# A change to a kernel

A Trainium2 kernel in raw Bass. Each change is traced through the code before it is run; then its result is given, and at the end why.

## The inputs

From the reference program:

~~~python
kernel_name = 'mk_sandwich_d2_jaxref_r8_48b1c0'
~~~

The reference program's inputs, by name, type and shape:

~~~text
L0_attn_x: float32 [2, 1024, 128]
L0_attn_mem: float32 [64, 128]
L0_attn_wq: float32 [128, 128]
L0_attn_wk: float32 [128, 128]
L0_attn_wv: float32 [128, 128]
L0_attn_wo: float32 [128, 128]
L0_attn_w1: float32 [512, 128]
L0_attn_b1: float32 [512]
L0_attn_w2: float32 [128, 512]
L0_attn_b2: float32 [128]
L0_attn_lin1: float32 [128, 128]
L0_attn_lin2: float32 [128, 128]
L0_attn_alpha: float32 []
L0_attn_theta: float32 []
L0_ffn_router_w: float32 [8, 128]
L0_ffn_Wg: float32 [8, 352, 128]
L0_ffn_Wu: float32 [8, 352, 128]
L0_ffn_Wd: float32 [8, 128, 352]
L1_attn_Wd_q_w: float32 [128, 64]
L1_attn_Wd_q_b: float32 [64]
L1_attn_Wu_q_w: float32 [64, 128]
L1_attn_Wu_q_b: float32 [128]
L1_attn_Wq_r_w: float32 [64, 128]
L1_attn_Wq_r_b: float32 [128]
L1_attn_Wk_r_w: float32 [128, 128]
L1_attn_Wk_r_b: float32 [128]
L1_attn_Wd_kv_w: float32 [128, 64]
L1_attn_Wd_kv_b: float32 [64]
L1_attn_Wu_k_w: float32 [64, 128]
L1_attn_Wu_k_b: float32 [128]
L1_attn_Wu_v_w: float32 [64, 128]
L1_attn_Wu_v_b: float32 [128]
L1_attn_Wo_w: float32 [128, 128]
L1_attn_Wo_b: float32 [128]
L1_ffn_W_r: float32 [128, 128]
L1_ffn_W_k: float32 [128, 128]
L1_ffn_W_v: float32 [128, 128]
L1_ffn_mu_r: float32 [128]
L1_ffn_mu_k: float32 [128]
~~~

## The kernel

This version passes the check below. Parts that the changes do not touch are left out, as marked.

~~~python
from contextlib import ExitStack
import numpy as np
import concourse.bass as bass
from concourse import mybir
F32 = mybir.dt.float32
BF16 = mybir.dt.bfloat16
U32 = mybir.dt.uint32
ALU = mybir.AluOpType
ACT = mybir.ActivationFunctionType
AX = mybir.AxisListType
P = 128
B, S, D = 2, 1024, 128
# ... lines 13 to 16 left out
TOK = B * S
TT = TOK // P
# ... lines 19 to 21 left out
KW = P + WIN
PADC = P * (T0 + 1)
E, TOPK, I = 8, 2, 352
# ... lines 25 to 30 stand in the diff
          ("w1T", HID), ("w2", HID), ("w2T", HID)]
PACK_B = [("lin1T", D), ("lin2T", D), ("routerT", E), ("expert_no", E),
          ("WgT", E * I), ("WuT", E * I), ("WdT", E * I // P * D)]
# ... lines 34 to 43 left out
class Count:
    def __init__(self, sem):
        self.sem, self.n = sem, 0
    def add(self, ins):
        self.n += 1
        ins.then_inc(self.sem, 1)
        return self.n
def build(nc, packA, packB, packC, x_in, mem, out):
# ... lines 52 to 55 left out
    with ctx:
        def sb(name, shape, dt=F32, c=ctx):
            return c.enter_context(nc.sbuf_tensor(name, shape, dt))
        def sem(name):
            return ctx.enter_context(nc.semaphore(name))
# ... lines 61 to 63 left out
        def w(name):
            for off, t in held:
                if name in off:
                    a, n = off[name]
                    return t[:, a:a + n]
        ident = w("ident")
        idb = sb("idb", [P, P], BF16)
        X = sb("X", [P, TT, D])
        Y = sb("Y", [P, TT, D])
        stats, mv = sb("y_stats", [P, TT, 6]), sb("y_mv", [P, TT, 2])
        epsc = sb("epsc", [P, 1])
        ps = ctx.enter_context(nc.psum_tensor("ps", [P, 8, NB], F32))
        loaded_a, loaded_b, loaded_c, loaded_x = sem("loaded_a"), sem("loaded_b"), sem("loaded_c"), sem("loaded_x")
        y_summed, y_stats_done = sem("y_summed"), sem("y_stats_done")
        norm_sems = {n: sem("rn_" + n) for n in NORM_SEMS}
        def y_statistics(k):
            return RowStatistics(stats, mv, y_summed, y_stats_done, TT * k)
        first_layer(nc, sem, w, ident, idb, ps, X, Y, y_statistics(0), epsc, WA, WB, packA, packB, x_in, mem,
                    loaded_a, loaded_b, loaded_x)
# ... lines 83 to 95 stand in the diff
    for t in range(tiles):
        dve.wait_ge(chain.sem, last - tiles + 1 + t)
        n = chain.add(dve.bn_aggr(mv[:, t, :], stats[:, t, :]))
    return n
class RowStatistics:
    def __init__(self, stats, mv, summed, done, base):
        self.stats, self.mv, self.summed, self.done, self.base = stats, mv, summed, done, base
# ... lines 103 to 110 left out
    def block(self, dve, src, j):
        self.sums(dve, src, j)
        self.results(dve, j)
    def wait_all(self, dve):
# ... lines 115 to 225 stand in the diff
    with ExitStack() as c0:
        def sb(name, shape, dt=F32):
            return c0.enter_context(nc.sbuf_tensor(name, shape, dt))
# ... lines 229 to 233 left out
        with ExitStack() as c:
            def sbi(name, shape, dt=F32):
                return c.enter_context(nc.sbuf_tensor(name, shape, dt))
            XR = sbi("XR", [P, T0, D])
            XN = sbi("XN", [P, T0, D])
# ... lines 239 to 243 left out
            stats, mv = sbi("stats", [P, T0, 6]), sbi("mv", [P, T0, 2])
            std, rstd = sbi("std", [P, T0, 1]), sbi("rstd", [P, T0, 1])
# ... lines 246 to 261 left out
                def _(sp):
                    sp.dma_start(XR[NPM:P, 0, :], x_in[0:NPM, :]).then_inc(loaded_x, 16)
                    sp.dma_start(XR[:, 1:8, :], x_in[NPM:NPM + 7 * P, :].rearrange("(t p) d -> p t d", p=P)).then_inc(loaded_x, 16)
                    sp.dma_start(XR[0:NPM, 8, :], x_in[S - NPM:S, :]).then_inc(loaded_x, 16)
                    sp.dma_start(XR[:, 9:T0, :], x_in[S:TOK, :].rearrange("(t p) d -> p t d", p=P)).then_inc(loaded_x, 16)
                    for t, a, b in OWN:
                        sp.dma_start(XR[a:b, t, :], mem).then_inc(loaded_x, 16)
                        sp.dma_start(XN[a:b, t, :], mem).then_inc(mem_in, 16)
                    sp.dma_start(X[:, :, :], x_in.rearrange("(t p) d -> p t d", p=P)).then_inc(x_in_ready, 16)
                    sp.dma_start(WB[:, :], packB).then_inc(loaded_b, 16)
# ... lines 272 to 284 left out
                    def then(ins):
                        pool.wait_ge(cast, casts.add(ins))
# ... lines 287 to 380 left out
                    def turn(j):
                        if j >= 2:
                            pe.wait_ge(xt_ready, j - 1)
                        for t in range(4 * j, min(4 * j + 4, T0)):
                            pe.wait_ge(xn_ready, t + 1)
                            ins = pe.transpose(ps[:, j % 2, P * (t % 4):P * (t % 4 + 1)], XN[:, t, :], ident)
                        ins.then_inc(turned, 1)
# ... lines 388 to 423 left out
            SB = (0, 1)
# ... lines 425 to 595 left out
                def _(pool):
                    for g in range(T0):
                        if g:
                            pool.wait_ge(q["sums_done"], 2 * g)
                        pool.wait_ge(q["err_ready"], g + 1)
                        pool.tensor_tensor(errsum[:, :], errsum[:, :], err[:, :], ALU.add).then_inc(q["sums_done"], 1)
                        pool.wait_ge(q["dz_ready"], g + 1)
                        pool.tensor_tensor(dzsum[:, :], dzsum[:, :], dz[:, :], ALU.add).then_inc(q["sums_done"], 1)
        updated_mlp(nc, sem, w, ident, ps, XT, OT, dzsum, errsum, G1, G2, Y, y_stat, loaded_b)
def updated_mlp(nc, sem, w, ident, ps, XT, OT, dzsum, errsum, G1, G2, Y, y_stat, loaded_b):
    with ExitStack() as c:
        def sb(name, shape, dt=F32):
            return c.enter_context(nc.sbuf_tensor("um_" + name, shape, dt))
# ... lines 609 to 617 left out
        dve_done, bsum_ready, g2t_ready, g2s_ready, new_ready = (sem("um_dve_done"), sem("um_bsum_ready"),
                                                                 sem("um_g2t_ready"), sem("um_g2s_ready"), sem("um_new_ready"))
        z_ready, h_ready, swa_psum, swa_ready, mem_psum, mem_ready = (sem("um_z_ready"), sem("um_h_ready"), sem("um_swa_psum"),
                                                                      sem("um_swa_ready"), sem("um_mem_psum"), sem("um_mem_ready"))
        g_psum, tanh_ready, mg_ready, turned, y_ready = (sem("um_g_psum"), sem("um_tanh_ready"), sem("um_mg_ready"),
                                                         sem("um_turned"), sem("um_y_ready"))
        a_done = sem("um_a_done")
        NJ = TOK // NB
        cols = [SM * (j // 2) + NPM + NB * (j % 2) for j in range(NJ)]
        with nc.Block() as block:
# ... lines 628 to 722 left out
            def _(act):
                def y_of(j):
                    act.wait_ge(turned, j + 1)
                    act.activation(Y[:, 4 * j:4 * j + 4, :], ps[:, 6, :].rearrange("p (t d) -> p t d", d=D), ACT.Copy,
                                   scale=0.5).then_inc(y_ready, 1)
                act.wait_ge(new_ready, 4)
                for j in range(NJ):
# ... lines 730 to 744 left out
                    act.activation(t2[:, :], ps[:, 7, :], ACT.Tanh, scale=0.5).then_inc(tanh_ready, 1)
                y_of(NJ - 1)
                act.wait_ge(y_ready, NJ)
def wait(eng, sem, value):
# ... lines 749 to 801 stand in the diff
        comb = nc.dram_tensor("comb", [NJ, E, 4, P], F32, kind="Internal").ap()
        sg, cw, h = sb("sg", [P, 2, NB]), sb("cw", [P, 2, NB]), sb("h", [P, 2, NB])
        yT = sb("yT", [P, NB])
        ct_psum, ct_out, comb_out, cb_ready, gu_ready, silu_ready, cw_ready, mixed, h_ready, down_done, yt_out, turned, y_out = (
            sem("ex_" + n) for n in ("ct_psum ct_out comb_out cb_ready gu_ready silu_ready cw_ready mixed h_ready down_done yt_out "
                                     "turned y_out").split())
        GB, UB, YB, TB = 0, 2, 6, 7
# ... lines 809 to 821 left out
            return NC * i + (ch - 4 if ch >= 4 else ch - 2 if ch < 2 else ch - 4) + 1
# ... lines 823 to 829 stand in the diff
                    wait(pe, silu_ready, n - 1)
# ... lines 831 to 839 left out
                def turn(i):
                    wait(pe, yt_out, i + 1)
                    if isinstance(i, int) and i == 0:
                        pe.wait_ge(ct_out, 1)
                    wait(pe, y_out, i)
                    for n in range(4):
                        ins = pe.transpose(ps[:, TB, P * n:P * (n + 1)], yT[:, P * n:P * (n + 1)], ident)
                    ins.then_inc(turned, 1)
# ... lines 848 to 853 stand in the diff
                            down(i - 1, NC + ch - 2)
                        if ch == 3 and not first:
                            turn(i - 1)
# ... lines 857 to 861 left out
                    down(NJ - 1, ch)
# ... lines 863 to 868 stand in the diff
                    wait(act, down_done, NC * (i + 1))
                    wait(act, turned, i)
                    act.activation(yT[:, :], ps[:, YB, :], ACT.Copy).then_inc(yt_out, 1)
# ... lines 872 to 888 left out
                sum_out(NJ - 1)
# ... lines 890 to 895 stand in the diff
                        e, _ = owners(ch)
                        wait(pool, silu_ready, n + 1)
                        wait(pool, cb_ready, 16 * (E * i + e + 1))
                        wait(pool, h_ready, n - 1)
                        pool.tensor_tensor(cw[:, ch % 2, :], sg[:, ch % 2, :], CB[:, e, :], ALU.mult).then_inc(cw_ready, 1)
                body(0)
                with pool.Fori(1, NJ) as i:
# ... lines 903 to 908 stand in the diff
# ... lines 909 to 930 left out
                y_stat.block(dve, Y, NJ - 1)
# ... lines 932 to 937 stand in the diff
                sp.wait_ge(comb_out, 16 * NJ)
                def body(i):
                    for e in range(E):
                        wait(sp, cb_ready, 16 * (E * i + e))
                        wait(sp, h_ready, NC * (i - 1) + last_chunk(e) + 1)
                        src = comb[bass.ds(i, 1), e, :, :].rearrange("o t p -> (o t p)")
                        sp.dma_start(CB[:, e, :], src.partition_broadcast(P)).then_inc(cb_ready, 16)
# ... lines 945 to 951 stand in the diff
# ... lines 952 to 954 left out
    with ExitStack() as c0:
        def sb(name, shape, dt=F32):
            return c0.enter_context(nc.sbuf_tensor("sa_" + name, shape, dt))
        VA = sb("VA", [P, NG, KC, 4, DH1 + 1])
        ATT = sb("ATT", [P, B, KC, 4, 4 * DH1])
        parts_q = nc.dram_tensor("parts_q", [3, NG * DH1, 4 * S], BF16, kind="Internal").ap()
        parts_k = nc.dram_tensor("parts_k", [3, NG * DH1, 4 * S], BF16, kind="Internal").ap()
        QS, KS = sb("QS", [P, NQ, 4, S], BF16), sb("KS", [P, NQ, 4, S], BF16)
        rows_set, parts_out = sem("sa_rows_set"), (sem("sa_parts_out0"), sem("sa_parts_out1"))
        VG = sb("VG", [P, KC, 4, 32])
        MS = sb("MS", [P, 2, KC, KR], BF16)
# ... lines 966 to 972 left out
        def stack(sp, g):
# ... lines 974 to 976 left out
            for i in range(3):
                rows = slice(3 * DH1 * i, 3 * DH1 * (i + 1))
                q_i = parts_q[i, bass.ds(DH1 * g, DH1), :].unsqueeze(0).to_broadcast([3, DH1, 4 * S])
                for dst, src in ((QS, q_i), (KS, parts_k[:, bass.ds(DH1 * g, DH1), :])):
                    sp.dma_start(dst[rows, bass.ds(g % NQ, 1), :, :].rearrange("r o h n -> r (o h n)"), src).then_inc(stacked, 16)
# ... lines 982 to 987 stand in the diff
            SPL = sbi("SPL", [P, 2, 2, 3, NB], BF16)
            ct_psum, ct_ready, q_psum, k_psum, v_psum, q_read, k_read, v_read, dve_done = (
                sem("sp_" + n) for n in "ct_psum ct_ready q_psum k_psum v_psum q_read k_read v_read dve_done".split())
            qk_ready, first_part, rest_ready, second_part, split = (
                sem("sp_" + n) for n in "qk_ready first_part rest_ready second_part split".split())
            NJ = TOK // NB
# ... lines 994 to 999 stand in the diff
                    pool.memset(VG[:, :, :, :], 0.0).then_inc(zeroed, 1)
                    pool.memset(MS[:, :, :, :], 0.0).then_inc(zeroed, 1)
                    pool.wait_ge(zeroed, 2)
                @block.tensor
                def _(pe):
                    def down(j):
# ... lines 1006 to 1012 stand in the diff
# ... lines 1013 to 1027 left out
                def _(act):
                    def compressed(j):
# ... lines 1030 to 1036 stand in the diff
                        for k in range(2):
# ... lines 1038 to 1044 left out
                def _(dve):
                    chain = Count(dve_done)
                    def third_part(u):
# ... lines 1048 to 1053 stand in the diff
                        cos, sin = w("cos")[:, pos], w("sin")[:, pos]
                        for k, (bank, psum, read, bs) in enumerate((((1, 2, 3), q_psum, q_read, ("b_uq", "b_qr", "b_qr_sw")),
# ... lines 1056 to 1076 left out
                        for n in range(4):
                            ins = dve.tensor_tensor(VA[:, 4 * b:4 * b + 4, kc + n, :, 0:DH1],
# ... lines 1079 to 1087 left out
                def _(sp):
                    for j in range(NJ):
                        b, pos = j // 2, slice(NB * (j % 2), NB * (j % 2 + 1))
                        for k, parts in enumerate((parts_q, parts_k)):
                            sp.wait_ge(split, 2 * j + k + 1)
                            dst = parts[:, D // 4 * b:D // 4 * (b + 1), :].rearrange("i r (h n) -> (r h) i n", h=4)
                            sp.dma_start(dst[:, :, pos], SPL[:, j % 2, k, :, :]).then_inc(parts_out[j % 2], 16)
                        if j == 1:
                            sp.wait_ge(parts_out[0], 16 * 2)
                            sp.wait_ge(parts_out[1], 16 * 2)
                            sp.wait_ge(rows_set, 1 + 3)
                            stack(sp, 0)
        PR = sb("PR", [P, 2, 4, S])
        OU = sb("OU", [P, S])
        MX = sb("MX", [P, 4, KC, 2])
        NM, R1, R2 = sb("NM", [P, KC]), sb("R1", [P, KC]), sb("R2", [P, KC])
        RD = sb("RD", [P, KC, 4])
        (st_used, pv_done, s_ready, smax_done, ms_ready, vg_ready, ou_ready, turned, small_done,
         rd_ready) = (sem("sm_" + n) for n in
                              "st_used pv_done s_ready smax_done ms_ready vg_ready ou_ready turned small_done rd_ready".split())
# ... lines 1108 to 1139 left out
        with nc.Block() as block:
            @block.sync
            def _(sp):
                for k in range(2):
                    sp.wait_ge(parts_out[k], 16 * TOK // NB)
                for g in range(1, NQ):
                    sp.wait_ge(rows_set, 1 + 3 * (g + 1))
                    stack(sp, g)
                with sp.Fori(NQ, NG) as g:
                    stack(sp, g)
# ... lines 1150 to 1202 left out
                def turn(g, n):
                    wait(pe, ou_ready, 2 * g + n + 1)
                    for qt in range(4):
                        ins = pe.transpose(ps[:, PV + n, P * qt:P * (qt + 1)], OU[:, NB * n + P * qt:NB * n + P * (qt + 1)], ident)
                    ins.then_inc(turned, 1)
# ... lines 1208 to 1271 left out
            def _(dve):
# ... lines 1273 to 1316 left out
                body(NG - 1, False, True)
                for n in range(2):
                    divide(NG - 1, n)
                dve.wait_ge(rd_ready, 4 * NG)
        attT = sb("attT", [P, 2, 4, P])
        t_ready, t_out, o_ready, y_ready = sem("so_t_ready"), sem("so_t_out"), sem("so_o_ready"), sem("so_y_ready")
        with nc.Block() as block:
            @block.tensor
            def _(pe):
                for j in range(TT // 4):
# ... lines 1327 to 1337 left out
            def _(act):
                for j in range(TT // 4):
                    act.wait_ge(t_ready, j + 1)
                    wait(act, o_ready, j - 1)
                    act.activation(attT[:, j % 2, :, :], ps[:, j % 2, :].rearrange("p (t d) -> p t d", d=P), ACT.Copy).then_inc(t_out, 1)
            @block.vector
            def _(dve):
                for j in range(TT // 4):
                    dve.wait_ge(o_ready, j + 1)
                    dve.tensor_tensor(Y[:, 4 * j:4 * j + 4, :], ps[:, 2 + j % 2, :].rearrange("p (t d) -> p t d", d=D),
                                      w("b_o_row").unsqueeze(1).to_broadcast([P, 4, D]), ALU.add).then_inc(y_ready, 1)
# ... lines 1349 to 1359 stand in the diff
        r, kr, ka, o = sb("r", [P, 2, NB]), sb("kr", [P, 2, NB]), sb("ka", [P, 2, NB]), sb("o", [P, 2, NB])
        one_minus, shifted, zero, mixed = sem("cm_one_minus"), sem("cm_shifted"), sem("cm_zero"), sem("cm_mixed")
        rk_ready, r_out, k_out, ka_ready, v_ready, o_ready, turned, y_ready = (
            sem("cm_" + n) for n in "rk_ready r_out k_out ka_ready v_ready o_ready turned y_ready".split())
        with nc.Block() as block:
            @block.vector
            def _(dve):
# ... lines 1367 to 1369 left out
                def mix(j):
                    cols = slice(NB * j, NB * (j + 1))
                    for n, (mu, p, x) in enumerate((("mu_r", pr, xr), ("mu_k", pk, xk))):
# ... lines 1373 to 1378 stand in the diff
                    dve.wait_ge(k_out, j + 1)
                    wait(dve, v_ready, j - 1)
                    dve.tensor_tensor(ka[:, j % 2, :], kr[:, j % 2, :], kr[:, j % 2, :], ALU.mult).then_inc(ka_ready, 1)
# ... lines 1382 to 1386 left out
                    dve.tensor_tensor(o[:, j % 2, :], r[:, j % 2, :], ps[:, 4 + j % 2, :], ALU.mult).then_inc(o_ready, 1)
                    if j >= 2:
                        dve.wait_ge(y_ready, j - 1)
                        y_stat.block(dve, Y, j - 2)
# ... lines 1391 to 1399 stand in the diff
            @block.tensor
            def _(pe):
                def rk(j):
                    pe.wait_ge(mixed, 2 * (j + 1))
                    wait(pe, r_out, j - 1)
# ... lines 1405 to 1410 stand in the diff
                    wait(pe, y_ready, j - 1)
                    for n in range(4):
                        ins = pe.transpose(ps[:, 6 + j % 2, P * n:P * (n + 1)], o[:, j % 2, P * n:P * (n + 1)], ident)
                    ins.then_inc(turned, 1)
# ... lines 1415 to 1422 left out
                turn(NJ - 1)
            @block.scalar
            def _(act):
                def shift(j):
                    first = 1 if j % (S // NB) == 0 else 0
                    for n, dst in enumerate((pr, pk)):
                        act.activation(dst[:, NB * j + first:NB * (j + 1)], XNT[:, NB * j + first - 1:NB * (j + 1) - 1], ACT.Copy,
                                       scale=om[:, n:n + 1]).then_inc(shifted, 1)
                def y_of(j):
                    act.wait_ge(turned, j + 1)
# ... lines 1433 to 1440 stand in the diff
                    act.activation(kr[:, j % 2, :], ps[:, 2 + j % 2, :], ACT.Relu).then_inc(k_out, 1)
                    wait(act, o_ready, j - 1)
                    act.activation(r[:, j % 2, :], ps[:, j % 2, :], ACT.Sigmoid).then_inc(r_out, 1)
                    if j + 2 < NJ:
                        shift(j + 2)
# ... lines 1446 to 1452 stand in the diff
        a = np.asarray(parts[name])
# ... lines 1454 to 1456 left out
    return np.ascontiguousarray(np.concatenate(cols, axis=1))
def _layout(x):
    def col(v):
        return np.asarray(v).reshape(-1, 1)
    def rows(v, n=P):
# ... lines 1462 to 1495 left out
    cc = {
        "Wdown": np.concatenate([q["Wd_q_w"], q["Wd_kv_w"]], 1),
        "Wuq": low(q["Wu_q_w"][:, order]), "Wqr": low(q["Wq_r_w"][:, order]), "Wqr_sw": low(q["Wq_r_w"][:, pair]),
        "Wuk": high(q["Wu_k_w"][:, order]), "Wkr": q["Wk_r_w"][:, order], "Wkr_sw": q["Wk_r_w"][:, pair], "Wuv": high(q["Wu_v_w"]),
        "b_down": col(np.concatenate([q["Wd_q_b"], q["Wd_kv_b"]])), "b_uq": col(q["Wu_q_b"][order]), "b_qr": col(q["Wq_r_b"][order]),
        "b_qr_sw": col(q["Wq_r_b"][pair]), "b_uk": col(q["Wu_k_b"][order]), "b_kr": col(q["Wk_r_b"][order]), "b_kr_sw": col(q["Wk_r_b"][pair]),
# ... lines 1502 to 1527 left out
~~~

## The check

Each version is built for the chip and then run in the instruction-level simulator with its race detector on. The run must end, and the outputs must be finite and agree with the reference within bounds. A version can fail by a data race, a semaphore race, a deadlock, NaN or inf, wrong values, a read of memory that it has not written, or a refusal by the build. The simulator fills memory that was never written with NaN and refuses most reads of bytes that still belong to an earlier tile.

## Change 1, to the kernel above

~~~diff
--- before.py
+++ after.py
@@ -25,6 +25,7 @@
 NH1, DH1 = 16, 8
 DC = 64
 NB = 512
+NJT = TOK // NB
 EPS = 1e-5
 PACK_A = [("woT", D), ("wqT", D), ("wkT", D), ("wvT", D), ("ident", P), ("headmask", NH0), ("b1row", HID),
           ("b2row", D), ("alpha", 1), ("theta", 1), ("b1col", HC), ("b2col", 1), ("ones", 1), ("masks", 3 * KW), ("ones3", P),
@@ -83,13 +84,11 @@
         WC = sb("WC", [P, nC])
         held.append((offC, WC))
         XNT = sb("XNT", [P, TOK])
-        residual_norm(nc, norm_sems, ident, ps, X, Y, mv, XNT, epsc, 0)
-        experts(nc, sem, w, ident, ps, XNT, Y, y_statistics(1), loaded_b, WC, packC, loaded_c)
-        residual_norm(nc, norm_sems, ident, ps, X, Y, mv, XNT, epsc, 1)
-        second_attention(nc, sem, w, ident, idb, ps, XNT, Y, y_statistics(2), loaded_c)
-        residual_norm(nc, norm_sems, ident, ps, X, Y, mv, XNT, epsc, 2)
-        channel_mix(nc, sem, w, ident, ps, XNT, Y, y_statistics(3))
-        residual_norm(nc, norm_sems, ident, ps, X, Y, mv, None, epsc, 3, out)
+        def norm(number, c, banks, out=None):
+            return ResidualNorm(nc, c, norm_sems, ident, ps, X, Y, y_statistics(number), XNT, epsc, number, banks, out)
+        experts(nc, sem, w, ident, ps, XNT, Y, norm, y_statistics(1), loaded_b, WC, packC, loaded_c)
+        second_attention(nc, sem, w, ident, idb, ps, XNT, Y, norm, y_statistics(2), loaded_c)
+        channel_mix(nc, sem, w, ident, ps, XNT, Y, norm, y_statistics(3), out)
 def norm_statistics(dve, chain, src, tiles, stats, mv):
     for t in range(tiles):
         last = chain.add(dve.bn_stats(stats[:, t, :], src[:, t, :]))
@@ -115,111 +114,122 @@
         dve.wait_ge(self.done, self.base + TT)
 NORM_SEMS = {"std_ready": TT // 4, "factors": TT // 2, "std2_ready": TT // 4, "factors2": TT // 2, "xp_ready": TT, "x_summed": TT, "x_stats": TT,
              "x_ready": TT // 4, "xn_ready": TT - 4, "xn_last": 4, "turned": TT // 4, "evac": TT // 4, "stored": 0}
-def residual_norm(nc, sems, ident, ps, X, Y, mv, XNT, epsc, number, out=None):
-    NJ = TT // 4
-    with ExitStack() as c:
+class ResidualNorm:
+    def __init__(self, nc, c, sems, ident, ps, X, Y, y_stat, XNT, epsc, number, banks, out=None):
         def sb(name, shape, dt=F32):
             return c.enter_context(nc.sbuf_tensor("r%d_" % number + name, shape, dt))
-        std, rstd, shift = sb("std", [P, TT, 1]), sb("rstd", [P, TT, 1]), sb("shift", [P, TT, 1])
-        stats2, mv2 = sb("stats2", [P, TT, 6]), sb("mv2", [P, TT, 2])
-        std2, rstd2, shift2 = sb("std2", [P, TT, 1]), sb("rstd2", [P, TT, 1]), sb("shift2", [P, TT, 1])
-        XP = sb("XP", [P, TT, D])
-        XN = sb("XN", [P, TT, D])
-        def at_least(eng, name, value):
-            eng.wait_ge(sems[name], NORM_SEMS[name] * number + value)
-        block = c.enter_context(nc.Block())
-        four = [slice(4 * j, 4 * j + 4) for j in range(NJ)]
-        @block.vector
-        def _(dve):
-            own = RowStatistics(stats2, mv2, sems["x_summed"], sems["x_stats"], TT * number)
-            def factors(j, src, std, rstd, shift, deviation, ready):
-                at_least(dve, deviation, j + 1)
-                dve.reciprocal(rstd[:, four[j], :], std[:, four[j], :]).then_inc(sems[ready], 1)
-                at_least(dve, ready, 2 * j + 1)
-                dve.scalar_tensor_tensor(out=shift[:, four[j], :], in0=src[:, four[j], 0:1], scalar=-1.0, in1=rstd[:, four[j], :],
-                                         op0=ALU.mult, op1=ALU.mult).then_inc(sems[ready], 1)
-            def factors_y(j):
-                factors(j, mv, std, rstd, shift, "std_ready", "factors")
-            def sum_x(j):
-                for t in range(4 * j, 4 * j + 4):
-                    dve.scalar_tensor_tensor(out=XP[:, t, :], in0=Y[:, t, :], scalar=rstd[:, t, :], in1=X[:, t, :],
-                                             op0=ALU.mult, op1=ALU.add).then_inc(sems["xp_ready"], 1)
-                at_least(dve, "xp_ready", 4 * j + 4)
-                own.block(dve, XP, j)
-            def factors_x(j):
-                factors(j, mv2, std2, rstd2, shift2, "std2_ready", "factors2")
-            for j in range(NJ):
-                factors_y(j)
-            for j in range(NJ):
-                if out is None:
-                    sum_x(j)
-                    if j:
-                        factors_x(j - 1)
-                else:
-                    at_least(dve, "xp_ready", 4 * j + 4)
-                    dve.tensor_tensor(X[:, four[j], :], X[:, four[j], :], XP[:, four[j], :], ALU.add).then_inc(sems["x_ready"], 1)
-            if out is None:
-                factors_x(NJ - 1)
-                at_least(dve, "factors2", 2 * NJ)
-                for t in range(4 * (NJ - 1), TT):
-                    dve.tensor_scalar(XN[:, t, :], XP[:, t, :], rstd2[:, t, :], shift2[:, t, :], ALU.mult,
-                                      ALU.add).then_inc(sems["xn_last"], 1)
-        @block.scalar
-        def _(act):
-            def scaled(dst, src, scale, bias, ready):
-                for t in range(4 * j, 4 * j + 4):
-                    act.activation(dst[:, t, :], src[:, t, :], ACT.Identity, bias=bias[:, t, :], scale=scale[:, t, :]).then_inc(sems[ready], 1)
-            for j in range(NJ):
-                act.activation(std[:, four[j], :], mv[:, four[j], 1:2], ACT.Sqrt, bias=epsc[:, :]).then_inc(sems["std_ready"], 1)
-            if out is not None:
-                for j in range(NJ):
-                    at_least(act, "factors", 2 * j + 2)
-                    scaled(XP, Y, rstd, shift, "xp_ready")
+        self.sems, self.ident, self.ps, self.X, self.Y, self.XNT, self.epsc = sems, ident, ps, X, Y, XNT, epsc
+        self.number, self.banks, self.out, self.y_stat, self.mv = number, banks, out, y_stat, y_stat.mv
+        self.std, self.rstd, self.shift = sb("std", [P, TT, 1]), sb("rstd", [P, TT, 1]), sb("shift", [P, TT, 1])
+        self.XP = sb("XP", [P, TT, D])
+        if out is None:
+            self.mv2 = sb("mv2", [P, TT, 2])
+            self.own = RowStatistics(sb("stats2", [P, TT, 6]), self.mv2, sems["x_summed"], sems["x_stats"], TT * number)
+            self.std2, self.rstd2, self.shift2 = sb("std2", [P, TT, 1]), sb("rstd2", [P, TT, 1]), sb("shift2", [P, TT, 1])
+            self.XN = sb("XN", [P, TT, D])
+    def at_least(self, eng, name, value):
+        eng.wait_ge(self.sems[name], NORM_SEMS[name] * self.number + value)
+    def factors(self, dve, j, src, std, rstd, shift, deviation, ready):
+        g = slice(4 * j, 4 * j + 4)
+        self.at_least(dve, deviation, j + 1)
+        dve.reciprocal(rstd[:, g, :], std[:, g, :]).then_inc(self.sems[ready], 1)
+        self.at_least(dve, ready, 2 * j + 1)
+        dve.scalar_tensor_tensor(out=shift[:, g, :], in0=src[:, g, 0:1], scalar=-1.0, in1=rstd[:, g, :],
+                                 op0=ALU.mult, op1=ALU.mult).then_inc(self.sems[ready], 1)
+    def factors_y(self, dve, j):
+        self.factors(dve, j, self.mv, self.std, self.rstd, self.shift, "std_ready", "factors")
+    def factors_x(self, dve, j):
+        self.factors(dve, j, self.mv2, self.std2, self.rstd2, self.shift2, "std2_ready", "factors2")
+    def sum_x(self, dve, j):
+        for t in range(4 * j, 4 * j + 4):
+            dve.scalar_tensor_tensor(out=self.XP[:, t, :], in0=self.Y[:, t, :], scalar=self.rstd[:, t, :], in1=self.X[:, t, :],
+                                     op0=ALU.mult, op1=ALU.add).then_inc(self.sems["xp_ready"], 1)
+        self.at_least(dve, "xp_ready", 4 * j + 4)
+        self.own.block(dve, self.XP, j)
+    def vector(self, dve):
+        for j in range(NJT):
+            self.factors_y(dve, j)
+        for j in range(NJT):
+            self.sum_x(dve, j)
+            if j:
+                self.factors_x(dve, j - 1)
+        self.factors_x(dve, NJT - 1)
+        self.at_least(dve, "factors2", 2 * NJT)
+        for t in range(TT - 4, TT):
+            dve.tensor_scalar(self.XN[:, t, :], self.XP[:, t, :], self.rstd2[:, t, :], self.shift2[:, t, :], ALU.mult,
+                              ALU.add).then_inc(self.sems["xn_last"], 1)
+    def deviation_y(self, act, j):
+        g = slice(4 * j, 4 * j + 4)
+        act.wait_ge(self.y_stat.done, self.y_stat.base + 4 * j + 4)
+        act.activation(self.std[:, g, :], self.mv[:, g, 1:2], ACT.Sqrt, bias=self.epsc[:, :]).then_inc(self.sems["std_ready"], 1)
+    def deviation_x(self, act, j):
+        g = slice(4 * j, 4 * j + 4)
+        self.at_least(act, "x_stats", 4 * j + 4)
+        act.activation(self.std2[:, g, :], self.mv2[:, g, 1:2], ACT.Sqrt, bias=self.epsc[:, :]).then_inc(self.sems["std2_ready"], 1)
+    def scaled(self, act, j, dst, src, scale, bias, ready):
+        for t in range(4 * j, 4 * j + 4):
+            act.activation(dst[:, t, :], src[:, t, :], ACT.Identity, bias=bias[:, t, :], scale=scale[:, t, :]).then_inc(self.sems[ready], 1)
+    def xnt_of(self, act, j):
+        self.at_least(act, "turned", j + 1)
+        act.activation(self.XNT[:, NB * j:NB * (j + 1)], self.ps[:, self.banks[j], :], ACT.Copy).then_inc(self.sems["evac"], 1)
+    def scalar(self, act, after):
+        for j in range(NJT):
+            self.deviation_y(act, j)
+        self.deviation_x(act, 0)
+        for j in range(NJT):
+            if j + 1 < NJT:
+                self.deviation_x(act, j + 1)
+                self.at_least(act, "factors2", 2 * j + 2)
+                self.scaled(act, j, self.XN, self.XP, self.rstd2, self.shift2, "xn_ready")
+            if j:
+                self.xnt_of(act, j - 1)
+                after(j - 1)
+        self.xnt_of(act, NJT - 1)
+        after(NJT - 1)
+    def gpsimd(self, pool):
+        for j in range(NJT):
+            g = slice(4 * j, 4 * j + 4)
+            self.at_least(pool, "factors", 2 * j + 2)
+            self.at_least(pool, "xp_ready", 4 * j + 4)
+            pool.tensor_tensor(self.X[:, g, :], self.XP[:, g, :], self.shift[:, g, :].to_broadcast([P, 4, D]),
+                               ALU.add).then_inc(self.sems["x_ready"], 1)
+        self.at_least(pool, "x_ready", NJT)
+    def turn(self, pe, j):
+        for n in range(4):
+            t = 4 * j + n
+            if j < NJT - 1:
+                self.at_least(pe, "xn_ready", t + 1)
             else:
-                def deviation(j):
-                    at_least(act, "x_stats", 4 * j + 4)
-                    act.activation(std2[:, four[j], :], mv2[:, four[j], 1:2], ACT.Sqrt, bias=epsc[:, :]).then_inc(sems["std2_ready"], 1)
-                deviation(0)
-                for j in range(NJ):
-                    if j + 1 < NJ:
-                        deviation(j + 1)
-                    if j + 1 < NJ:
-                        at_least(act, "factors2", 2 * j + 2)
-                        scaled(XN, XP, rstd2, shift2, "xn_ready")
-                    if j:
-                        at_least(act, "turned", j)
-                        act.activation(XNT[:, NB * (j - 1):NB * j], ps[:, j - 1, :], ACT.Copy).then_inc(sems["evac"], 1)
-                at_least(act, "turned", NJ)
-                act.activation(XNT[:, NB * (NJ - 1):NB * NJ], ps[:, NJ - 1, :], ACT.Copy).then_inc(sems["evac"], 1)
-                at_least(act, "evac", NJ)
-        @block.gpsimd
-        def _(pool):
-            if out is None:
-                for j in range(NJ):
-                    at_least(pool, "factors", 2 * j + 2)
-                    at_least(pool, "xp_ready", 4 * j + 4)
-                    pool.tensor_tensor(X[:, four[j], :], XP[:, four[j], :], shift[:, four[j], :].to_broadcast([P, 4, D]),
-                                       ALU.add).then_inc(sems["x_ready"], 1)
-                at_least(pool, "x_ready", NJ)
-        @block.tensor
-        def _(pe):
-            if out is None:
-                for t in range(TT):
-                    if t < TT - 4:
-                        at_least(pe, "xn_ready", t + 1)
-                    else:
-                        at_least(pe, "xn_last", t + 1 - (TT - 4))
-                    ins = pe.transpose(ps[:, t // 4, P * (t % 4):P * (t % 4 + 1)], XN[:, t, :], ident)
-                    if t % 4 == 3:
-                        ins.then_inc(sems["turned"], 1)
-        @block.sync
-        def _(sp):
-            if out is not None:
-                rows = out.rearrange("(t p) d -> p t d", p=P)
-                for j in range(NJ):
-                    at_least(sp, "x_ready", j + 1)
-                    sp.dma_start(rows[:, four[j], :], X[:, four[j], :]).then_inc(sems["stored"], 16)
-                at_least(sp, "stored", 16 * NJ)
+                self.at_least(pe, "xn_last", n + 1)
+            ins = pe.transpose(self.ps[:, self.banks[j], P * n:P * (n + 1)], self.XN[:, t, :], self.ident)
+        ins.then_inc(self.sems["turned"], 1)
+    def last_scalar(self, act):
+        for j in range(NJT):
+            self.deviation_y(act, j)
+        for j in range(NJT // 2):
+            self.at_least(act, "factors", 2 * j + 2)
+            self.scaled(act, j, self.XP, self.Y, self.rstd, self.shift, "xp_ready")
+    def last_vector(self, dve):
+        for j in range(NJT):
+            self.factors_y(dve, j)
+        for j in range(NJT // 2):
+            for t in range(TT // 2 + 4 * j, TT // 2 + 4 * j + 4):
+                self.at_least(dve, "factors", 2 * (t // 4) + 2)
+                dve.tensor_scalar(self.XP[:, t, :], self.Y[:, t, :], self.rstd[:, t, :], self.shift[:, t, :], ALU.mult,
+                                  ALU.add).then_inc(self.sems["xn_ready"], 1)
+            self.last_sum(dve, j, "xp_ready", 4 * j + 4)
+        for j in range(NJT // 2):
+            self.last_sum(dve, NJT // 2 + j, "xn_ready", 4 * j + 4)
+    def last_sum(self, dve, j, name, count):
+        g = slice(4 * j, 4 * j + 4)
+        self.at_least(dve, name, count)
+        dve.tensor_tensor(self.X[:, g, :], self.X[:, g, :], self.XP[:, g, :], ALU.add).then_inc(self.sems["x_ready"], 1)
+    def store(self, sp):
+        rows = self.out.rearrange("(t p) d -> p t d", p=P)
+        for j in range(NJT):
+            self.at_least(sp, "x_ready", j + 1)
+            sp.dma_start(rows[:, 4 * j:4 * j + 4, :], self.X[:, 4 * j:4 * j + 4, :]).then_inc(self.sems["stored"], 16)
+        self.at_least(sp, "stored", 16 * NJT)
 def first_layer(nc, sem, w, ident, idb, ps, X, Y, y_stat, epsc, WA, WB, packA, packB, x_in, mem,
                 loaded_a, loaded_b, loaded_x):
     SCALE = 1.0 / float(np.sqrt(DH0).astype(np.float32))
@@ -749,53 +759,17 @@
     if isinstance(value, int) and value <= 0:
         return
     eng.wait_ge(sem, value)
-def experts(nc, sem, w, ident, ps, XNT, Y, y_stat, loaded_b, WC, packC, loaded_c):
+def experts(nc, sem, w, ident, ps, XNT, Y, norm, y_stat, loaded_b, WC, packC, loaded_c):
     with ExitStack() as c:
         def sb(name, shape, dt=F32):
             return c.enter_context(nc.sbuf_tensor("ex_" + name, shape, dt))
+        n0 = norm(0, c, (0, 1, 2, 3))
+        comb_ready = sem("ex_comb_ready")
         L, M8, I8 = sb("L", [P, TT, E]), sb("M8", [P, TT, 8]), sb("I8", [P, TT, 8], U32)
         IF = sb("IF", [P, TT, 2])
         dd, ee, dn, w1, w2 = (sb(n, [P, TT, 1]) for n in ("dd", "ee", "dn", "w1", "w2"))
         c1, c2, C1, C2, COMB = (sb(n, [P, TT, E]) for n in ("c1", "c2", "C1", "C2", "COMB"))
         dve_done, logits_ready, d_ready, e_ready = sem("ex_dve_done"), sem("ex_logits_ready"), sem("ex_d_ready"), sem("ex_e_ready")
-        with nc.Block() as block:
-            @block.sync
-            def _(sp):
-                sp.dma_start(WC[:, :], packC).then_inc(loaded_c, 16)
-            @block.tensor
-            def _(pe):
-                pe.wait_ge(loaded_b, 16)
-                for t in range(TT):
-                    ins = pe.matmul(ps[:, 0, E * t:E * (t + 1)], XNT[:, P * t:P * (t + 1)], w("routerT"), start=True, stop=True)
-                ins.then_inc(logits_ready, 1)
-            @block.scalar
-            def _(act):
-                act.wait_ge(d_ready, 1)
-                act.activation(ee[:, :, :], dd[:, :, :], ACT.Exp).then_inc(e_ready, 1)
-            @block.vector
-            def _(dve):
-                chain = Count(dve_done)
-                def then(ins):
-                    dve.wait_ge(dve_done, chain.add(ins))
-                dve.wait_ge(logits_ready, 1)
-                then(dve.tensor_copy(L[:, :, :], ps[:, 0, 0:TT * E].rearrange("p (t e) -> p t e", e=E)))
-                for t in range(TT):
-                    n = chain.add(dve.max(M8[:, t, :], L[:, t, :]))
-                dve.wait_ge(dve_done, n)
-                for t in range(TT):
-                    n = chain.add(dve.max_index(I8[:, t, :], M8[:, t, :], L[:, t, :]))
-                then(dve.tensor_tensor(dd[:, :, :], M8[:, :, 1:2], M8[:, :, 0:1], ALU.subtract))
-                dve.nop().then_inc(d_ready, 1)
-                dve.wait_ge(e_ready, 1)
-                then(dve.tensor_scalar(dn[:, :, :], ee[:, :, :], 1.0, None, ALU.add))
-                then(dve.reciprocal(w1[:, :, :], dn[:, :, :]))
-                then(dve.tensor_tensor(w2[:, :, :], ee[:, :, :], w1[:, :, :], ALU.mult))
-                then(dve.tensor_copy(IF[:, :, :], I8[:, :, 0:2]))
-                no = w("expert_no").unsqueeze(1).to_broadcast([P, TT, E])
-                for k, (cc, CC, ww) in enumerate(((c1, C1, w1), (c2, C2, w2))):
-                    then(dve.tensor_tensor(cc[:, :, :], IF[:, :, k:k + 1].to_broadcast([P, TT, E]), no, ALU.is_equal))
-                    then(dve.tensor_tensor(CC[:, :, :], cc[:, :, :], ww[:, :, :].to_broadcast([P, TT, E]), ALU.mult))
-                then(dve.tensor_tensor(COMB[:, :, :], C1[:, :, :], C2[:, :, :], ALU.add))
         NJ, NC = TOK // NB, E * I // P
         combT = sb("combT", [P, P])
         CB = sb("CB", [P, E, NB])
@@ -823,7 +797,18 @@
         with nc.Block() as block:
             @block.tensor
             def _(pe):
-                pe.transpose(ps[:, TB, 0:P], COMB[:, :, :].rearrange("p t e -> p (t e)"), ident).then_inc(ct_psum, 1)
+                def logits(j):
+                    n0.at_least(pe, "evac", j + 1)
+                    for t in range(4 * j, 4 * j + 4):
+                        ins = pe.matmul(ps[:, TB, E * t:E * (t + 1)], XNT[:, P * t:P * (t + 1)], w("routerT"), start=True, stop=True)
+                    if j == NJT - 1:
+                        ins.then_inc(logits_ready, 1)
+                pe.wait_ge(loaded_b, 16)
+                for j in range(NJT):
+                    n0.turn(pe, j)
+                    if j:
+                        logits(j - 1)
+                logits(NJT - 1)
                 def gate_up(i, ch):
                     n = NC * i + ch
                     x = XNT[:, bass.ds(NB * i, NB)]
@@ -848,6 +833,9 @@
                 def body(i, first):
                     for ch in range(NC):
                         gate_up(i, ch)
+                        if ch == 1 and first:
+                            pe.wait_ge(comb_ready, 1)
+                            pe.transpose(ps[:, TB, 0:P], COMB[:, :, :].rearrange("p t e -> p (t e)"), ident).then_inc(ct_psum, 1)
                         if ch >= 2:
                             down(i, ch - 2)
                         elif not first:
@@ -863,6 +851,9 @@
                 turn(NJ - 1)
             @block.scalar
             def _(act):
+                n0.scalar(act, lambda j: None)
+                act.wait_ge(d_ready, 1)
+                act.activation(ee[:, :, :], dd[:, :, :], ACT.Exp).then_inc(e_ready, 1)
                 act.wait_ge(ct_psum, 1)
                 act.activation(combT[:, :], ps[:, TB, 0:P], ACT.Copy).then_inc(ct_out, 1)
                 def sum_out(i):
@@ -890,6 +881,7 @@
                 y_of(NJ - 1)
             @block.gpsimd
             def _(pool):
+                n0.gpsimd(pool)
                 def body(i):
                     for ch in range(NC):
                         n = NC * i + ch
@@ -903,6 +895,30 @@
                     body(i)
             @block.vector
             def _(dve):
+                n0.vector(dve)
+                chain = Count(dve_done)
+                def then(ins):
+                    dve.wait_ge(dve_done, chain.add(ins))
+                dve.wait_ge(logits_ready, 1)
+                then(dve.tensor_copy(L[:, :, :], ps[:, TB, 0:TT * E].rearrange("p (t e) -> p t e", e=E)))
+                for t in range(TT):
+                    n = chain.add(dve.max(M8[:, t, :], L[:, t, :]))
+                dve.wait_ge(dve_done, n)
+                for t in range(TT):
+                    n = chain.add(dve.max_index(I8[:, t, :], M8[:, t, :], L[:, t, :]))
+                then(dve.tensor_tensor(dd[:, :, :], M8[:, :, 1:2], M8[:, :, 0:1], ALU.subtract))
+                dve.nop().then_inc(d_ready, 1)
+                dve.wait_ge(e_ready, 1)
+                then(dve.tensor_scalar(dn[:, :, :], ee[:, :, :], 1.0, None, ALU.add))
+                then(dve.reciprocal(w1[:, :, :], dn[:, :, :]))
+                then(dve.tensor_tensor(w2[:, :, :], ee[:, :, :], w1[:, :, :], ALU.mult))
+                then(dve.tensor_copy(IF[:, :, :], I8[:, :, 0:2]))
+                no = w("expert_no").unsqueeze(1).to_broadcast([P, TT, E])
+                for k, (cc, CC, ww) in enumerate(((c1, C1, w1), (c2, C2, w2))):
+                    then(dve.tensor_tensor(cc[:, :, :], IF[:, :, k:k + 1].to_broadcast([P, TT, E]), no, ALU.is_equal))
+                    then(dve.tensor_tensor(CC[:, :, :], cc[:, :, :], ww[:, :, :].to_broadcast([P, TT, E]), ALU.mult))
+                then(dve.tensor_tensor(COMB[:, :, :], C1[:, :, :], C2[:, :, :], ALU.add))
+                dve.nop().then_inc(comb_ready, 1)
                 def body(i, first, last):
                     for ch in range(NC):
                         n = NC * i + ch
@@ -932,6 +948,7 @@
                 y_stat.wait_all(dve)
             @block.sync
             def _(sp):
+                sp.dma_start(WC[:, :], packC).then_inc(loaded_c, 16)
                 sp.wait_ge(ct_out, 1)
                 for j in range(NJ):
                     sp.dma_start(comb[j, :, :, :].rearrange("e t p -> t e p"), combT[4 * E * j:4 * E * (j + 1), :]).then_inc(comb_out, 16)
@@ -945,7 +962,7 @@
                 for i in range(NJ):
                     body(i)
                 sp.wait_ge(cb_ready, 16 * E * NJ)
-def second_attention(nc, sem, w, ident, idb, ps, XNT, Y, y_stat, loaded_c):
+def second_attention(nc, sem, w, ident, idb, ps, XNT, Y, norm, y_stat, loaded_c):
     NG = B * NH1 // 4
     KC = S // P
     SCALE = 1.0 / float(np.sqrt(np.float32(NH1 + DC + DC)))
@@ -982,6 +999,7 @@
         with ExitStack() as c:
             def sbi(name, shape, dt=F32):
                 return c.enter_context(nc.sbuf_tensor("sp_" + name, shape, dt))
+            n1 = norm(1, c, (7, 6, 5, 4))
             CT = sbi("CT", [P, 2, NB])
             r1, r2, r3 = (sbi(n, [P, NB]) for n in ("r1", "r2", "r3"))
             qk, rest = sbi("qk", [P, 2, NB]), sbi("rest", [P, 2, NB])
@@ -994,6 +1012,7 @@
             with nc.Block() as block:
                 @block.gpsimd
                 def _(pool):
+                    n1.gpsimd(pool)
                     pool.memset(VA[:, :, :, :, DH1:DH1 + 1], 1.0).then_inc(rows_set, 1)
                     stack_rows(pool, 0)
                     pool.wait_ge(rows_set, 4)
@@ -1006,7 +1025,13 @@
                         wait(pe, ct_ready, j)
                         pe.matmul(ps[:, 0, :], w("Wdown"), XNT[:, NB * j:NB * (j + 1)], start=True, stop=True).then_inc(ct_psum, 1)
                     pe.wait_ge(loaded_c, 16)
+                    n1.turn(pe, 0)
+                    n1.turn(pe, 1)
+                    n1.at_least(pe, "evac", 1)
                     down(0)
+                    n1.turn(pe, 2)
+                    n1.turn(pe, 3)
+                    n1.at_least(pe, "evac", NJT)
                     for j in range(NJ):
                         x, ct = XNT[:, NB * j:NB * (j + 1)], CT[:, j % 2, :]
                         if j + 1 < NJ:
@@ -1030,7 +1055,7 @@
                         act.wait_ge(ct_psum, j + 1)
                         wait(act, v_psum, j - 1)
                         act.activation(CT[:, j % 2, :], ps[:, 0, :], ACT.Identity, bias=w("b_down")).then_inc(ct_ready, 1)
-                    compressed(0)
+                    n1.scalar(act, lambda j: compressed(0) if j == 1 else None)
                     for j in range(NJ):
                         if j + 1 < NJ:
                             compressed(j + 1)
@@ -1048,6 +1073,7 @@
                         dve.wait_ge(second_part, u + 1)
                         dve.tensor_tensor(SPL[:, (u // 2) % 2, u % 2, 2, :], rest[:, u % 2, :], SPL[:, (u // 2) % 2, u % 2, 1, :],
                                           ALU.subtract).then_inc(split, 1)
+                    n1.vector(dve)
                     dve.wait_ge(rows_set, 1)
                     for j in range(NJ):
                         pos = slice(NB * (j % 2), NB * (j % 2 + 1))
@@ -1349,11 +1375,13 @@
                     dve.wait_ge(y_ready, j + 1)
                     y_stat.block(dve, Y, j)
                 y_stat.wait_all(dve)
-def channel_mix(nc, sem, w, ident, ps, XNT, Y, y_stat):
+def channel_mix(nc, sem, w, ident, ps, XNT, Y, norm, y_stat, out):
     NJ = TOK // NB
     with ExitStack() as c:
         def sb(name, shape, dt=F32):
             return c.enter_context(nc.sbuf_tensor("cm_" + name, shape, dt))
+        n2 = norm(2, c, (4, 5, 6, 7))
+        n3 = norm(3, c, None, out)
         om = sb("om", [P, 2])
         pr, pk = sb("pr", [P, TOK]), sb("pk", [P, TOK])
         xr, xk = sb("xr", [P, TOK]), sb("xk", [P, TOK])
@@ -1373,6 +1401,7 @@
                         dve.wait_ge(shifted, 2 * j + n + 1)
                         dve.scalar_tensor_tensor(out=x[:, cols], in0=XNT[:, cols], scalar=w(mu), in1=p[:, cols],
                                                  op0=ALU.mult, op1=ALU.add).then_inc(mixed, 1)
+                n2.vector(dve)
                 mix(0)
                 mix(1)
                 for j in range(NJ):
@@ -1391,9 +1420,10 @@
                 for j in (NJ - 2, NJ - 1):
                     dve.wait_ge(y_ready, j + 1)
                     y_stat.block(dve, Y, j)
-                y_stat.wait_all(dve)
+                n3.last_vector(dve)
             @block.gpsimd
             def _(pool):
+                n2.gpsimd(pool)
                 for b in range(B):
                     for dst in (pr, pk):
                         pool.memset(dst[:, S * b:S * b + 1], 0.0).then_inc(zero, 1)
@@ -1405,6 +1435,8 @@
                     wait(pe, k_out, j - 1)
                     pe.matmul(ps[:, j % 2, :], w("W_rT"), xr[:, NB * j:NB * (j + 1)], start=True, stop=True)
                     pe.matmul(ps[:, 2 + j % 2, :], w("W_kT"), xk[:, NB * j:NB * (j + 1)], start=True, stop=True).then_inc(rk_ready, 1)
+                for j in range(NJT):
+                    n2.turn(pe, j)
                 rk(0)
                 def turn(j):
                     pe.wait_ge(o_ready, j + 1)
@@ -1433,8 +1465,7 @@
                     act.activation(Y[:, 4 * j:4 * j + 4, :], ps[:, 6 + j % 2, :].rearrange("p (t d) -> p t d", d=D),
                                    ACT.Copy).then_inc(y_ready, 1)
                 act.wait_ge(one_minus, 2)
-                shift(0)
-                shift(1)
+                n2.scalar(act, lambda j: shift(j) if j < 2 else None)
                 for j in range(NJ):
                     act.wait_ge(rk_ready, j + 1)
                     wait(act, ka_ready, j - 1)
@@ -1446,7 +1477,10 @@
                     if j:
                         y_of(j - 1)
                 y_of(NJ - 1)
-                act.wait_ge(y_ready, NJ)
+                n3.last_scalar(act)
+            @block.sync
+            def _(sp):
+                n3.store(sp)
 def _packed(pack, parts):
     cols = []
     for name, n in pack:
~~~

### Trace

1. Inventory, in diff order.
 - New constant `NJT = TOK // NB` = 4.
 - `build`: four `residual_norm` calls go; a factory `norm` is passed into `experts`, `second_attention` and `channel_mix`.
 - `residual_norm` becomes class `ResidualNorm`, using the same shared semaphores at base `NORM_SEMS[name] * number`. The last norm splits XP between ACT (tiles 0-7) and DVE (8-15).
 - `experts`: n0 on banks 0-3. Router logits go to bank `TB` = 7, the COMB transpose moves behind `gate_up(0, 1)`, `comb_ready` is new, and the packC DMA moves.
 - `second_attention`: n1 on banks 7, 6, 5, 4, with `compressed(0)` as a callback.
 - `channel_mix`: n2 on banks 4-7 and n3 in the same Block; `shift(0)` and `shift(1)` become callbacks; `n2.vector(dve)` goes before `mix(0)`, `n2.gpsimd(pool)` before the memsets, and `store` is on sync.

2. Norm pipeline, n0. ACT issues four `deviation_y` (done 4, 8, 12, 16). DVE `factors_y` waits for std_ready 1..4 and brings factors to 8. `sum_x(0)` needs no other engine. `factors_x(0)` waits for std2_ready 1, which ACT's `deviation_x(0)` gives after x_stats 4. ACT j=0: `deviation_x(1)`, factors2 2, scaled tiles 0-3. At j=3 it only evacuates block 2, then block 3. The last four XN tiles come from DVE through xn_last 1..4. Every wait has an earlier producer, so this closes without a cycle.

3. Semaphore bases. Per norm: xp_ready 16, xn_ready 12, xn_last 4, factors 8, turned 4, evac 4, x_ready 4. The three full norms emit exactly these. n3 emits xp_ready 8 above 48 and xn_ready 8 above 36; its waits ask for at most 8 of each. `stored` starts at 0 and reaches 64. Closed.

4. Experts on PE. Could `gate_up` overwrite banks 0-3 before evacuation? `logits(NJT - 1)` waits for evac 4 first. Logits use disjoint columns `E * t` of bank 7, each with `start=True`. The Trainium skill's PSUM page says that such a start clears bits, not data, and none of these groups accumulates later, so all 128 columns survive. DVE reads them after logits_ready 1; the COMB transpose writes bank 7 only after comb_ready, behind that read. Closed.

5. Does waiting at ch=1 for comb_ready deadlock? `gate_up(0, 0)` and `gate_up(0, 1)` wait for silu_ready -1 and 0, so those waits are skipped. ACT does n0.scalar, the Exp after d_ready, then waits for ct_psum 1. DVE gets e_ready and gives comb_ready; PE transposes; ACT goes on. Pool finishes n0.gpsimd from factors and xp_ready before its first cw. The chain is acyclic.

6. Second attention. PE: turn 0, turn 1, evac 1, `down(0)` into bank 0. ACT at j=1 scales block 1, then evacuates block 0; at j=2 it scales block 2, evacuates block 1 and calls `compressed(0)`, for which ct_psum 1 is already reachable. PE turns 2 and 3, then waits for evac 4 before the projections reuse banks. `n1.vector(dve)` stands before `dve.wait_ge(rows_set, 1)`. That placement matters, since Pool does n1.gpsimd before the rows_set memset. Closed.

7. Channel mix, Pool. The order is now `n2.gpsimd(pool)`, then four `pool.memset(dst[:, S * b:S * b + 1], 0.0).then_inc(zero, 1)`. n2.gpsimd opens with `at_least(pool, "factors", 2)`, value 8*2+2 = 18. Only DVE's `factors_y`, inside `n2.vector(dve)`, raises factors past 16.

8. Who waits for `zero`, and where? `mix(0)` on DVE reads `p[:, 0:512]`, column 0 included, which Pool's memset writes (shift starts at column 1 for j=0). The passing version must order that read. Numbered lines leave few places.
 - Pool's old body is lines 1395-1399, printed whole, with no wait.
 - ACT up to shift is printed whole (1424-1437): it waits only for `one_minus` 2, and `shift` contains no wait.
 - `mix` is whole (1370-1375), with only the `shifted` wait before its instruction.
 - PE touches neither pr nor pk.
 The only unprinted lines ahead of `mix(0)` that can order it are DVE's 1367-1369. These must also produce the two `one_minus` increments, as no printed line does. Their text is not shown, but a zero wait there is forced by the passing version's ordered read.

9. Where does `n2.vector(dve)` stand relative to 1367-1369? It is inserted after the body of `mix`, before `mix(0)`, hence behind those lines. DVE therefore waits for `zero` (four memsets over B=2 and two buffers) before any norm-2 factor. Pool waits for factors 18 before the first memset, so `zero` stays at 0. ACT finishes its `deviation_y` instructions, then stops in `deviation_x(0)` for x_stats; PE stops for xn_ready; sync stops for x_ready. Nothing else raises zero or factors. The cycle is DVE to Pool to DVE on every schedule.

10. Could an earlier block cover `zero`? It is created as `sem("cm_zero")` in this function, and pr and pk are allocated here, so no.

11. The rest of channel mix, briefly. Banks 4-7 are evacuated by ACT before k_out, so v and turn would follow. `shift(j)` follows `xnt_of(j)`, so `shifted` covers the XNT read. n3 reads X written by Pool in n2, covered by the same zero wait, since Pool memsets only after x_ready. Space: n2 adds about 17 KiB and n3 about 8 KiB to about 48 KiB of mix buffers; a full total cannot be formed.

12. Weighing: the experts and attention changes close, so the run should reach channel mix. There the DVE wait for `zero` stands ahead of the factors that Pool now needs before writing the zeros. The forecast is a deadlock, with the remaining doubt in the three unprinted lines, whose content is inferred from the read they must protect.

Verdict before the run: it deadlocks (chance of passing: 9 in 100).

### Result

The version failed with a data race.

~~~text
RaceCondition: Single-core race (core 0)
WRITE(sa_MX) without proper synchronization with prior op READ(sp_SPL) that updates sa_parts_out0 to 48, but this WRITE only waited on sa_parts_out0 >= 32. The prior op is SDMA packets on HWDGE queue of SP (qSPDynamicHW) engines 0,1,2,3,4,5,6,7,8,9,10,11,12,13,14,15 (#57 on engine 0).
Prior Instruction I-5028 :  SP DMACopy wait:S[sp_split]>=5 out=[dt.bfloat16@parts_q_set+131072:[[1024, 128], [262144, 3], [1, 512]]] in=[dt.bfloat16@sp_SPL_set:[[6144, 128], [512, 3], [1, 512]]] queue=qSPDynamicHW mode=Copy oob_is_err=True cce_op=AluOpType.bypass single_packet=False ant_dge_precooked=True  update:S[sa_parts_out0]+=16
Current Instruction I-8249 : DVE TensorReduce wait:S[sm_s_ready]>=1 out=[dt.float32@sa_MX_set:[[64, 128], [1, 2]]] in=[dt.float32@ps_set:[[4096, 128], [512, 2], [1, 512]]] op=AluOpType.max axis=AxisListType.X  update:S[sm_smax_done]++1
~~~

## Trying a fix

The prior op is SP's j=2, k=0 read of `SPL` (`sp_split` >= 5), taking `parts_out[0]` to 48. The first Block's sync waits only for 32, at j == 1; the wait for 64 stands in the next Block and orders no DVE write. `n1 = norm(1, ...)` ahead of `SPL` likely moved it under `MX`. Both full counts, 2 x 2 x 16 = 64, belong before that Block ends, covering every reuse. The same slip, a use without its completion wait: `shift` reads `XNT` behind `xnt_of` without `evac`. Steps 7-10's `zero` cycle likely follows; memsets first break it, but remove step 11's cover for Pool's X writes, so DVE needs n2's `x_ready` before n3.

~~~diff
--- before.py
+++ after.py
@@ -1124,4 +1124,6 @@
                             sp.wait_ge(rows_set, 1 + 3)
                             stack(sp, 0)
+                    for k in range(2):
+                        sp.wait_ge(parts_out[k], 16 * TOK // NB)
         PR = sb("PR", [P, 2, 4, S])
         OU = sb("OU", [P, S])
@@ -1421,11 +1423,12 @@
                     dve.wait_ge(y_ready, j + 1)
                     y_stat.block(dve, Y, j)
+                n2.at_least(dve, "x_ready", NJT)
                 n3.last_vector(dve)
             @block.gpsimd
             def _(pool):
-                n2.gpsimd(pool)
                 for b in range(B):
                     for dst in (pr, pk):
                         pool.memset(dst[:, S * b:S * b + 1], 0.0).then_inc(zero, 1)
+                n2.gpsimd(pool)
             @block.tensor
             def _(pe):
@@ -1457,4 +1460,5 @@
             def _(act):
                 def shift(j):
+                    n2.at_least(act, "evac", j + 1)
                     first = 1 if j % (S // NB) == 0 else 0
                     for n, dst in enumerate((pr, pk)):
~~~

All eight DMA reads of `SPL` finish before its Block ends, so the later buffers may take its bytes. In channel mix the zeros no longer wait for factors, `shift(j)` waits for evac 8 + j + 1, already issued, and DVE waits for x_ready 12 before n3 raises it. No buffer is added. The remaining risk is an ordering in the left-out lines of channel mix, which the first run never reached. Chance of passing: 80 in 100.

The patched version passed the check.

The run confirms the repair as a whole, though not on a chip. It cures the race: both full counts now precede the Block's end, giving up the overlap of the last reads with the next Block. "orders no DVE write" is too wide: that wait precedes `stack(sp, 1)`, so later groups' DVE writes follow it. The first does not. The `zero` hunk guesses at left-out lines; it, `evac` and `x_ready` were not tested alone.

## Why change 1 failed

The rule comes from the message and the Trainium skill's DMA page: only the full completion count shows that a DMA has finished. Before the change, packed in order, `MX` (bytes 36864-37120 of the freed space) lay above `SPL` (18432-30720). The 17280 bytes of `n1` move `SPL` to 35712-48000. `SPL` already lay under `PR`, whose first writer is left out.

A chip could send overwritten values to `parts_q`; not run.

For the `XNT` read the rule is that an engine's read of its own earlier write needs a wait that covers that write, or an explicit drain.

The trace in hindsight. No step visited buffer lifetimes in `second_attention`. Step 6 followed banks and engine waits, wrote "Closed", and never asked which DMAs still read `sp_` buffers when the inner stack ends. Laying `n1`, `SPL` and the later `PR`, `OU`, `MX` out in order would have raised that question.

Steps 8 to 10 forecast a cycle in `channel_mix`. The run stopped on the earlier race, so step 12 is false in "the experts and attention changes close", and the runs do not confirm the cycle, which rests on an inferred `zero` wait. The patched version puts the memsets before `n2.gpsimd(pool)`, so that cycle is absent there.

Step 11 is false in "`shift(j)` follows `xnt_of(j)`, so `shifted` covers the XNT read". `shifted` is raised after the read. In the failing version ACT reads XNT right after its own write with no wait on `evac`. The Trainium skill's VectorE page shows a ScalarE result read stale in a similar case. The patched version adds `n2.at_least(act, "evac", j + 1)`.

Step 11 also lets the `zero` wait cover Pool's writes of X. That cover holds only while the memsets follow `x_ready`, the very order that closes the forecast cycle. With the memsets first, the patched version waits for `x_ready` by name.

To carry over. When a change moves buffers in a scope that closes while DMAs may still read or write them, recompute which later tensors land on those bytes. Check that every write to those tensors comes after the full completion count of those DMAs; a wait for the earlier DMAs on the same semaphore does not cover the later ones.
